# A change to a kernel

A Trainium2 kernel in raw Bass for eight cores. Each change is traced through the code before it is run; then its result is given, and at the end why.

## The inputs

The reference program's inputs, by name, type and shape, before any split over the cores:

~~~text
L0_attn_a_x: float32 [8, 2048, 1024]
L0_attn_a_Wq: float32 [1024, 1024]
L0_attn_a_Wk: float32 [1024, 1024]
L0_attn_a_Wv: float32 [1024, 1024]
L0_attn_b_norm1_w: float32 [1024]
L0_attn_b_Wq: float32 [1024, 1024]
L0_attn_b_Wk: float32 [1024, 1024]
L0_attn_b_Wv: float32 [1024, 1024]
L0_attn_b_beta_w: float32 [1024, 1]
L0_attn_b_beta_b: float32 [1]
L0_attn_b_Wo: float32 [1024, 1024]
L0_attn_b_alpha_logit: float32 [1024]
L0_attn_b_norm2_w: float32 [1024]
L0_attn_b_w_gate: float32 [1024, 2048]
L0_attn_b_w_up: float32 [1024, 2048]
L0_attn_b_w_down: float32 [2048, 1024]
L0_ffn_w_router: float32 [1024]
L0_ffn_W1: float32 [1024, 4096]
L0_ffn_b1: float32 [4096]
L0_ffn_W2: float32 [4096, 1024]
L0_ffn_b2: float32 [1024]
~~~

## The kernel

This version passes the check below. Parts that the changes do not touch are left out, as marked.

~~~python
import numpy as np
import ml_dtypes
from contextlib import ExitStack
import concourse.bass as bass
import concourse.mybir as mybir
from concourse.bass_utils import run_bass_kernel_spmd
F32 = mybir.dt.float32
BF16 = mybir.dt.bfloat16
I32 = mybir.dt.int32
AF = mybir.ActivationFunctionType
ALU = mybir.AluOpType
AX = mybir.AxisListType.X
BF = ml_dtypes.bfloat16
P = 128
B = 8
T = 2048
D = 1024
HID = 2048
FF = 4096
GAMMA = 0.96875
C2 = 256
NT = T // P
ND = D // P
# ... lines 24 to 34 stand in the diff
    c['ident32'] = np.eye(P, dtype=np.float32)
    c['ones32'] = np.ones((P, P), dtype=np.float32)
    jj = np.arange(P)[:, None]
    ii = np.arange(P)[None, :]
    c['mask_jle'] = (jj <= ii).astype(np.float32).astype(BF)
    c['mask_jlt'] = (jj < ii).astype(np.float32).astype(BF)
    c['eps_ln'] = np.full((P, 1), 1e-05, dtype=np.float32)
    c['eps_rms'] = np.full((P, 1), 1e-06, dtype=np.float32)
    mean_scale = [-1.0 if bi in DVE_STATS else -32.0 for bi in range(B)]
    c['mean_scale'] = np.tile(np.array(mean_scale, dtype=np.float32), (P, 1))
    return c
SIGNALS = [
    [('a_wv0', 16), ('ab_qmm', 8)],
    [('a_wv1', 16), ('ab_qev', 8)],
    [('a_wq', 16), ('ab_vecs', 80)],
    [('a_wk', 16), ('ab_wq_ld', 16)],
    [('a_wvsum_v', 1), ('ab_kev', 16)],
# ... lines 52 to 77 stand in the diff
    [('a_mmm', 8), ('ab_dldq', 128)],
    [('a_scan', 8), ('ab_dldv', 128)],
    [('a_prod', 16), ('ab_dGmm', 16)],
    [('a_xadd', 256), ('ab_wk_ld', 16)],
    [('ab_wv_ld', 16)],
    [('ab_wo_ld', 16)],
    [('ab_dVtr', 16)],
# ... lines 85 to 169 left out
    [('ld_c', 128)],
# ... lines 171 to 186 left out
class Mem:
    def __init__(self, nc, es):
        self.nc = nc
        self.es = es
    def sb(self, name, shape, dtype):
        return self.es.enter_context(self.nc.sbuf_tensor(name, list(shape), dtype))
    def ps(self, name, shape, dtype=F32):
        return self.es.enter_context(self.nc.psum_tensor(name, list(shape), dtype))
# ... lines 195 to 201 stand in the diff
        wD[nm] = nc.dram_tensor(nm, shape, F32, kind='ExternalInput').ap()
    cD = {}
    for nm, arr in consts.items():
        dt = BF16 if arr.dtype == BF else F32
        cD[nm] = nc.dram_tensor('c_' + nm, list(arr.shape), dt, kind='ExternalInput').ap()
    out = nc.dram_tensor('out', [T, D], F32, kind='ExternalOutput').ap()
    sel_dram = nc.dram_tensor('sel_dram', [T // 2, D], BF16)
    upd_dram = nc.dram_tensor('upd_dram', [T // 2, D], F32)
    y_dram = nc.dram_tensor('y_dram', [T, D], F32)
    q_dram = nc.dram_tensor('q_dram', [D, T], BF16)
    k_dram = nc.dram_tensor('k_dram', [T, D], BF16)
    vema_dram = nc.dram_tensor('vema_dram', [D, T], BF16)
    kv_scr = nc.dram_tensor('kv_scr', [2 * T, 2 * D], BF16)
# ... lines 215 to 223 stand in the diff
    for line in SIGNALS:
        h = b.es.enter_context(nc.semaphore(line[0][0]))
        base = 0
        for name, count in line:
            handles[name], bases[name], totals[name] = (h, base, count)
            base += count
    def sem(name):
        return handles[name]
    def at(name, count):
        return bases[name] + count
    def total(name):
        return totals[name]
    bc_reg = nc.gpsimd.alloc_register('bc_reg')
    x_tok = b.sb('x_tok', (P, NT * D), F32)
    cS = {}
    for nm, arr in consts.items():
        dt = BF16 if arr.dtype == BF else F32
        cS[nm] = b.sb('cs_' + nm, arr.shape, dt)
    st = {nm: b.sb('st_' + nm, (P, NT), F32) for nm in ['rstd', 'nmr']}
    bn12 = b.sb('st_bn12', (P, 12 * NT), F32)
    ag2 = b.sb('st_ag2', (P, 2 * NT), F32)
    yst = {nm: b.sb('yst_' + nm, (P, 129), F32) for nm in ['vsum']}
    yag = b.sb('yst_ag', (P, 256), F32)
    swv_tmp = b.sb('swv_tmp', (1, 1), F32)
    idx_tok = b.sb('idx_tok', (P, NT), I32)
    fb1_s = b.sb('fb1_s', (P, FF // P), F32)
# ... lines 250 to 262 stand in the diff
        return nc.alloc_sbuf_tensor_at(name, list(shape), dtype, offset=arena + int(kib * 1024))
    m_tok = at_kib('m_tok', (P, NT * D), BF16, 0)
    xln_fm = at_kib('xln_fm', (P, ND * T), BF16, 32)
    wbufA = at_kib('wbufA', (P, ND * D), BF16, 64)
    xb_buf_ = at_kib('xb_buf', (P, 2 * 2 * D), F32, 80)
    q_scr = xb_buf_[:, 0:T]
    prod_scr = xb_buf_[:, T:2 * T]
    tmp_buf_ = at_kib('tmp_buf', (P, 2 * 2 * D), F32, 96)
    rot_ = at_kib('rot', (P, 2 * D), BF16, 112)
    xln_rot = [rot_[:, 0:D], rot_[:, D:2 * D]]
    b2_bc = at_kib('b2_bc', (P, D), F32, 116)
    wvs_row = at_kib('wvs_row', (1, D), F32, 120)
# ... lines 275 to 297 left out
    fb2row = prod_scr[0:1, 0:D]
    rrow = wvs_row
    srow = q_scr[0:1, 0:T]
    def emit_attn_a():
        wv32 = at_kib('wv32', (P, ND * D), F32, 0)
        y_fm = at_kib('y_fm', (P, ND * T), BF16, 0)
# ... lines 304 to 320 stand in the diff
        yps = [es_ps.enter_context(nc.psum_tensor(f'yps{i}', [P, D], F32)) for i in range(2)]
        qps = es_ps.enter_context(nc.psum_tensor('qps', [P, D], F32))
        trq = es_ps.enter_context(nc.psum_tensor('trq', [P, D], BF16))
        try_ = es_ps.enter_context(nc.psum_tensor('try', [P, D], BF16))
        es_ps.close()
        es_ps = ExitStack()
# ... lines 327 to 343 stand in the diff
                s.dma_start(out=wv32[:, 4 * h * D:4 * (h + 1) * D].rearrange('p (k n) -> p k n', k=4),
                            in_=wD['aWv'].rearrange('(k p) n -> p k n', p=P)[:, 4 * h:4 * h + 4, :]).then_inc(sem(f'a_wv{h}'), 16)
# ... lines 346 to 355 stand in the diff
                            in_=x_all[bi:bi + 2, tt * P:(tt + 1) * P, :].rearrange('b p d -> p b d')).then_inc(sem(f'a_ld{k}'), 16)
        @blk.gpsimd
        def attn_a_gpsimd(g):
# ... lines 359 to 390 stand in the diff
            def stats(gi):
                js = [j for j in range(4) if 4 * (gi % 2) + j not in DVE_STATS]
                s.drain()
                for q, j in enumerate(js):
                    n = 4 * gi + j
                    u = unit_of(n)
                    s.wait_ge(sem(f'a_ld{u % NSLOT}'), at(f'a_ld{u % NSLOT}', 16 * (u // NSLOT + 1)))
                    s.activation(out=scr_s[:, q * D:(q + 1) * D], in_=x_tile(n), func=AF.Identity, scale=1.0 / (32.0 * D),
                                 accum_out=mv[:, 2 * n:2 * n + 1])
                s.drain()
                for q, j in enumerate(js):
                    n = 4 * gi + j
# ... lines 403 to 408 stand in the diff
                    s.drain()
                ii = s.activation(out=scr_s[:, dt % 3 * D:(dt % 3 + 1) * D], in_=wv32[:, dt * D:(dt + 1) * D], func=AF.Identity,
                                  accum_out=wvs_col[:, dt:dt + 1])
# ... lines 412 to 455 stand in the diff
                    t.wait_ge(sem('a_yev'), at('a_yev', tt))
                for dt in range(ND):
# ... lines 458 to 492 stand in the diff
                    t.wait_ge(sem('a_scan'), at('a_scan', c - 1))
                for nq in range(4):
                    for dt in range(ND):
                        ii = t.matmul(mps[c % 2][:, nq * 512:(nq + 1) * 512], lhsT=wk16[:, dt * D + c * P:dt * D + (c + 1) * P],
                                      rhs=y_fm[:, dt * T + nq * 512:dt * T + (nq + 1) * 512],
                                      start=(dt == 0), stop=(dt == ND - 1))
                ii.then_inc(sem('a_mmm'), 1)
        @blk.vector
        def attn_a_vector(v):
            v.wait_ge(sem('a_wv0'), at('a_wv0', 16))
# ... lines 503 to 562 stand in the diff
            v.tensor_reduce(out=wvs_mean, in_=qps[:, :], axis=AX, op=ALU.add)
            v.drain()
            v.tensor_scalar(out=wvs_mean, in0=wvs_mean, scalar1=-1.0 / D, scalar2=None, op0=ALU.mult)
            v.drain()
# ... lines 567 to 607 stand in the diff
                v.tensor_tensor_scan(out=sc[:, 1:T], data0=decay[:, 1:T], data1=mps[c % 2][:, 1:T], initial=0.0,
                                     op0=ALU.mult, op1=ALU.add).then_inc(sem('a_scan'), 1)
                v.drain()
                v.tensor_copy(sc[:, 0:1], sc[:, 1:2])
                v.drain()
                for side in range(2):
                    tt = c + side * (NT // 2)
                    v.tensor_tensor(out=x_tok[:, tt * D:(tt + 1) * D], in0=x_tok[:, tt * D:(tt + 1) * D],
                                    in1=sc[:, side::2], op=ALU.mult).then_inc(sem('a_prod'), 1)
    def bn_tile_hook(v, tt):
        v.drain()
        v.bn_stats(bn12[:, 12 * tt:12 * tt + 6], x_tok[:, tt * D:tt * D + 512])
        v.bn_stats(bn12[:, 12 * tt + 6:12 * tt + 12], x_tok[:, tt * D + 512:(tt + 1) * D])
    def emit_mod(inv, post_tile=None):
        V = f'v{inv}_'
        selv = sel_dram.ap()
        updv = upd_dram.ap()
        NQ4 = FF // D
        @blk.gpsimd
        def mod_gpsimd(g):
            g.wait_ge(sem('a_xadd'), at('a_xadd', total('a_xadd'))) if inv == 0 else (g.wait_ge(sem('ab_m_xadd'), at('ab_m_xadd', total('ab_m_xadd'))), g.wait_ge(sem('ab_pkadd'), at('ab_pkadd', total('ab_pkadd'))))
            g.dma_start(out=rrow[0:1, 0:D], in_=wD['f_router']).then_inc(sem(V + 'md_ldr'), 16)
            g.dma_start(out=w1buf[:, :].rearrange('p (k n) -> p k n', k=ND), in_=wD['fW1'].rearrange('(k p) n -> p k n', p=P)[:, :, 0:D]).then_inc(sem(V + 'md_ldw1'), 16)
            g.dma_start(out=w2buf[:, :].rearrange('p (k n) -> p k n', k=ND), in_=wD['fW2'].rearrange('(k p) n -> p k n', p=P)[:, 0:ND, :]).then_inc(sem(V + 'md_ldw2'), 16)
            if inv == 0:
                g.dma_start(out=fb1_s[:, :], in_=wD['fb1']).then_inc(sem('ld_fb1'), 16)
            g.dma_start(out=fb2row, in_=wD['fb2']).then_inc(sem(V + 'md_ldfb2'), 16)
# ... lines 635 to 638 left out
            for q in range(NQ4):
                if q + 1 < NQ4:
                    g.wait_ge(sem(V + 'h1_mm'), at(V + 'h1_mm', 8 * (q + 1)))
                    g.dma_start(out=w1buf[:, :].rearrange('p (k n) -> p k n', k=ND), in_=wD['fW1'].rearrange('(k p) n -> p k n', p=P)[:, :, (q + 1) * D:(q + 2) * D]).then_inc(sem(V + 'md_ldw1'), 16)
                for rt in range(8):
# ... lines 644 to 649 left out
                    if q > 0:
                        ii = g.dma_start(out=updv[rt * P:(rt + 1) * P, :], in_=stage_scr[par], accum_op=ALU.add)
# ... lines 652 to 654 left out
                if q + 1 < NQ4:
                    g.wait_ge(sem(V + 'h2_mm'), at(V + 'h2_mm', 8 * (q + 1)))
                    g.dma_start(out=w2buf[:, :].rearrange('p (k n) -> p k n', k=ND), in_=wD['fW2'].rearrange('(k p) n -> p k n', p=P)[:, (q + 1) * ND:(q + 2) * ND, :]).then_inc(sem(V + 'md_ldw2'), 16)
# ... lines 658 to 665 left out
        def mod_vector(v):
# ... lines 667 to 681 left out
            v.tensor_reduce(out=swv_tmp[0:1, 0:1], in_=rrow[0:1, :], axis=AX, op=ALU.add).then_inc(sem(V + 'sumr0'), 1)
# ... lines 683 to 712 left out
            v.tensor_scalar(out=msc_mw[:, :], in0=msc_rank[:, :], scalar1=float(T // 2), scalar2=None, op0=ALU.is_lt).then_inc(sem(V + 'rank'), 1)
# ... lines 714 to 767 left out
        def mod_scalar(s):
# ... lines 769 to 771 left out
            s.activation(out=st['rstd'][:, :], in_=st['rstd'][:, :], func=AF.Exp, scale=-0.5).then_inc(sem(V + 'rstd'), 1)
# ... lines 773 to 775 left out
            for tt in range(NT):
                if tt >= 2:
                    s.wait_ge(sem(f'{V}md_scat{(tt - 2) % 2}'), at(f'{V}md_scat{(tt - 2) % 2}', 16 * ((tt - 2) // 2 + 1)))
                s.activation(out=augb[tt % 2], in_=x_tok[:, tt * D:(tt + 1) * D], func=AF.Identity, scale=st['rstd'][:, tt:tt + 1], bias=st['nmr'][:, tt:tt + 1]).then_inc(sem(V + 'aug'), 1)
# ... lines 780 to 850 left out
        def mod_sync(s):
            s.wait_ge(sem(V + 'md_scat0'), at(V + 'md_scat0', total(V + 'md_scat0')))
            s.wait_ge(sem(V + 'md_scat1'), at(V + 'md_scat1', total(V + 'md_scat1')))
            s.dma_start(out=sel_tok[:, :].rearrange('p (c f) -> p c f', c=8), in_=sel_dram.ap().rearrange('(c p) f -> p c f', p=P)).then_inc(sem(V + 'md_selld'), 16)
# ... lines 855 to 897 left out
    ab_s1 = yag[:, 48:64]
# ... lines 899 to 908 left out
    def emit_attnb():
# ... lines 910 to 917 left out
        def attn_b_gpsimd(g):
            g.wait_ge(sem('v0_xadd'), at('v0_xadd', total('v0_xadd')))
            g.dma_start(out=n1w, in_=wD['b_n1']).then_inc(sem(V + 'vecs'), 16)
            g.dma_start(out=n2w, in_=wD['b_n2']).then_inc(sem(V + 'vecs'), 16)
            g.dma_start(out=alph, in_=wD['b_alpha']).then_inc(sem(V + 'vecs'), 16)
            g.dma_start(out=btw, in_=wD['b_betaw']).then_inc(sem(V + 'vecs'), 16)
            g.dma_start(out=swv_tmp[0:1, 0:1], in_=wD['b_betab']).then_inc(sem(V + 'vecs'), 16)
            g.dma_start(out=wbufA[:, :].rearrange('p (k n) -> p k n', k=ND), in_=wD['bWq'].rearrange('(k p) n -> p k n', p=P)).then_inc(sem(V + 'wq_ld'), 16)
# ... lines 926 to 933 left out
            g.dma_start(out=wbufA[:, :].rearrange('p (k n) -> p k n', k=ND), in_=wD['bWk'].rearrange('(k p) n -> p k n', p=P)).then_inc(sem(V + 'wk_ld'), 16)
            g.wait_ge(sem(V + 'kmm'), at(V + 'kmm', NT))
            g.dma_start(out=wbufA[:, :].rearrange('p (k n) -> p k n', k=ND), in_=wD['bWv'].rearrange('(k p) n -> p k n', p=P)).then_inc(sem(V + 'wv_ld'), 16)
            g.wait_ge(sem(V + 'vmm'), at(V + 'vmm', ND))
            g.dma_start(out=wbufA[:, :].rearrange('p (k n) -> p k n', k=ND), in_=wD['bWo'].rearrange('(k p) n -> p k n', p=P)).then_inc(sem(V + 'wo_ld'), 16)
            for k in range(NCK):
# ... lines 940 to 946 left out
                g.dma_start(out=kvscr[T + k * P:T + (k + 1) * P, :], in_=vtok_c[:, :]).then_inc(sem('ab_ovt'), 16)
# ... lines 948 to 958 left out
        def attn_b_vector(v):
# ... lines 960 to 978 left out
            v.tensor_scalar(out=ab_eb[:, :], in0=ab_asig[:, :], scalar1=-1.0, scalar2=1.0, op0=ALU.mult, op1=ALU.add).then_inc(sem(V + 'eb'), 1)
            hfm = xfm16[:, :].rearrange('p (dt t) -> p dt t', dt=ND)
            for tt in range(NT):
# ... lines 982 to 987 left out
                v.tensor_scalar(out=x_tok[:, tt * D:(tt + 1) * D], in0=x_tok[:, tt * D:(tt + 1) * D], scalar1=ab_s1[:, tt:tt + 1], scalar2=ab_nb[:, tt:tt + 1], op0=ALU.mult, op1=ALU.add).then_inc(sem(V + 'xl'), 1)
# ... lines 989 to 1096 left out
                        v.tensor_tensor(out=Mst[kp][:, 0:P], in0=cS['ident16'][:, :], in1=A2c[:, 0:P], op=ALU.subtract)
                        v.tensor_scalar(out=Mst[kp][:, P:C2], in0=A2c[:, P:C2], scalar1=-1.0, scalar2=None, op0=ALU.mult)
                        v.memset(Mst[kp][:, C2:C2 + P], 0.0)
                        v.tensor_tensor(out=Mst[kp][:, C2 + P:2 * C2], in0=cS['ident16'][:, :], in1=A2c[:, C2 + P:2 * C2], op=ALU.subtract)
# ... lines 1101 to 1110 left out
            for k in range(NCK):
# ... lines 1112 to 1149 left out
                for tm in range(2):
                    tt = 2 * k + tm
                    for nh in range(2):
                        src = psR[:, nh * 512:(nh + 1) * 512] if tm == 0 else psA[nh][:, 0:512]
                        v.tensor_tensor(out=x_tok[:, tt * D + nh * 512:tt * D + (nh + 1) * 512], in0=src, in1=x_tok[:, tt * D + nh * 512:tt * D + (nh + 1) * 512], op=ALU.add).then_inc(sem(V + 'dWo_ev'), 1)
        @blk.scalar
        def attn_b_scalar(s):
# ... lines 1157 to 1166 left out
            s.activation(out=ab_rstd[:, :], in_=ab_q2[:, :], func=AF.Exp, scale=-0.5).then_inc(sem(V + 'rstd'), 1)
# ... lines 1168 to 1178 left out
            for tt in range(NT):
# ... lines 1180 to 1182 left out
                s.activation(out=xln_rot[tt % 2], in_=x_tok[:, tt * D:(tt + 1) * D], func=AF.Identity, scale=asc[:, tt:tt + 1], bias=bsc[:, tt:tt + 1]).then_inc(sem(V + 'hem'), 1)
# ... lines 1184 to 1411 left out
        def attn_b_sync(s):
            for k in range(ND):
                s.wait_ge(sem(V + 'qev'), at(V + 'qev', k + 1))
                s.dma_start(out=q_dram[k * P:(k + 1) * P, :], in_=qkst[k % 2]).then_inc(sem(V + f'qst{k % 2}'), 16)
            for tt in range(NT):
                s.wait_ge(sem(V + 'kev'), at(V + 'kev', tt + 1))
                s.dma_start(out=k_dram[tt * P:(tt + 1) * P, :], in_=qkst[tt % 2][:, 0:1024]).then_inc(sem(V + f'kst{tt % 2}'), 16)
            for k in range(ND):
                s.wait_ge(sem(V + 'vscan'), at(V + 'vscan', k + 1))
                s.dma_start(out=vema_dram[k * P:(k + 1) * P, :], in_=qkst[k % 2]).then_inc(sem(V + f'vst{k % 2}'), 16)
# ... lines 1422 to 1427 left out
            for k in range(NCK):
# ... lines 1429 to 1436 left out
                s.dma_start(out=ktokP[k % 2].rearrange('p (tm d) -> p tm d', tm=2), in_=k_dram[k * C2:(k + 1) * C2, :].rearrange('(tm p) d -> p tm d', p=P)).then_inc(sem(V + 'dldk'), 16)
                s.dma_start(out=qP[k % 2].rearrange('p (dt t) -> p dt t', dt=ND), in_=q_dram[:, k * C2:(k + 1) * C2].rearrange('(dt p) t -> p dt t', p=P)).then_inc(sem(V + 'dldq'), 16)
                s.dma_start(out=vfmP[k % 2].rearrange('p (dt t) -> p dt t', dt=ND), in_=vema_dram[:, k * C2:(k + 1) * C2].rearrange('(dt p) t -> p dt t', p=P)).then_inc(sem(V + 'dldv'), 16)
# ... lines 1440 to 1447 left out
            for k in range(NCK):
# ... lines 1449 to 1462 left out
                s.dma_start(out=ktokS.rearrange('p (tm d) -> p tm d', tm=2), in_=k_dram[k * C2:(k + 1) * C2, :].rearrange('(tm p) d -> p tm d', p=P)).then_inc(sem('ab_ikt'), 16)
                s.dma_start(out=qS.rearrange('p (dt t) -> p dt t', dt=ND), in_=q_dram[:, k * C2:(k + 1) * C2].rearrange('(dt p) t -> p dt t', p=P)).then_inc(sem('ab_iq'), 16)
                s.dma_start(out=vtokS, in_=kvscr[T + k * P:T + (k + 1) * P, :]).then_inc(sem('ab_ivt'), 16)
# ... lines 1466 to 1470 left out
    def emit_mlp():
# ... lines 1472 to 1475 left out
        def mlp_vector(v):
# ... lines 1477 to 1487 left out
            v.tensor_tensor(out=ab_ms[:, :], in0=ab_ms[:, :], in1=ag2[:, 1::2], op=ALU.add).then_inc(sem(V + 'm_ms'), 1)
# ... lines 1489 to 1493 left out
            for fh in range(2):
# ... lines 1495 to 1501 left out
                for tb in range(NTB):
# ... lines 1503 to 1510 left out
                    for ttl in range(4):
# ... lines 1512 to 1514 left out
                        for nh in range(2):
                            src = psA[4 + ttl % 2][:, 0:512] if nh == 0 else psR[:, ttl % 2 * 512:ttl % 2 * 512 + 512]
                            v.tensor_tensor(out=x_tok[:, tt * D + nh * 512:tt * D + (nh + 1) * 512], in0=src, in1=x_tok[:, tt * D + nh * 512:tt * D + (nh + 1) * 512], op=ALU.add).then_inc(sem(V + 'm_xadd'), 1)
            v.drain()
            for tt in range(NT):
                v.wait_ge(sem(V + f'pk{tt % 2}'), at(V + f'pk{tt % 2}', 16 * (tt // 2 + 1)))
                v.drain()
                v.tensor_tensor(out=x_tok[:, tt * D:(tt + 1) * D], in0=pk_st[tt % 2], in1=x_tok[:, tt * D:(tt + 1) * D], op=ALU.add).then_inc(sem(V + 'pkadd'), 1)
                bn_tile_hook(v, tt)
        @blk.scalar
        def mlp_scalar(s):
# ... lines 1526 to 1528 left out
            s.activation(out=ab_rstd[:, :], in_=ab_rstd[:, :], func=AF.Exp, scale=-0.5).then_inc(sem(V + 'm_rstd'), 1)
            s.drain()
            for tt in range(NT):
                if tt >= 2:
                    s.wait_ge(sem(V + 'm_hev'), at(V + 'm_hev', 2 * (tt - 1)))
                s.activation(out=xln_rot[tt % 2], in_=x_tok[:, tt * D:(tt + 1) * D], func=AF.Identity, scale=ab_rstd[:, tt:tt + 1]).then_inc(sem(V + 'm_hem'), 1)
# ... lines 1535 to 1584 left out
        def mlp_gpsimd(g):
            for fh in range(2):
# ... lines 1587 to 1590 left out
                g.dma_start(out=wg_buf[:, :].rearrange('p (k n) -> p k n', k=ND), in_=wD['b_gate'].rearrange('(k p) n -> p k n', p=P)[:, :, fh * D:(fh + 1) * D]).then_inc(sem(V + f'wg{fh}'), 16)
# ... lines 1592 to 1596 left out
                g.dma_start(out=wu_buf[:, :].rearrange('p (k n) -> p k n', k=ND), in_=wD['b_up'].rearrange('(k p) n -> p k n', p=P)[:, :, fh * D:(fh + 1) * D]).then_inc(sem(V + f'wu{fh}'), 16)
# ... lines 1598 to 1602 left out
                g.dma_start(out=wd_buf[:, :].rearrange('p (k n) -> p k n', k=ND), in_=wD['b_down'].rearrange('(k p) n -> p k n', p=P)[:, fh * ND:(fh + 1) * ND, :]).then_inc(sem(V + f'wd{fh}'), 16)
        @blk.sync
        def mlp_sync(s):
            s.wait_ge(sem(V + 'm_xadd'), at(V + 'm_xadd', total(V + 'm_xadd')))
            s.wait_ge(sem(V + 'm_dmm'), at(V + 'm_dmm', total(V + 'm_dmm')))
            for tt in range(NT):
                if tt >= 2:
                    s.wait_ge(sem(V + 'pkadd'), at(V + 'pkadd', tt - 1))
                s.dma_start(out=pk_st[tt % 2], in_=y_dram[tt * P:(tt + 1) * P, :]).then_inc(sem(V + f'pk{tt % 2}'), 16)
# ... lines 1612 to 1617 left out
    def final_store(g):
        ov_ = out.rearrange('(tt p) d -> p tt d', p=P)
        xv_ = x_tok[:, :].rearrange('p (tt d) -> p tt d', tt=NT)
        for j in range(4):
            g.wait_ge(sem('v1_xadd'), at('v1_xadd', 4 * (j + 1)))
            g.dma_start(out=ov_[:, 4 * j:4 * j + 4, :], in_=xv_[:, 4 * j:4 * j + 4, :]).then_inc(sem('st_out'), 16)
        g.wait_ge(sem('st_out'), at('st_out', total('st_out')))
_CACHE = {}
def kernel(L0_attn_a_x, L0_attn_a_Wq, L0_attn_a_Wk, L0_attn_a_Wv, L0_attn_b_norm1_w, L0_attn_b_Wq, L0_attn_b_Wk, L0_attn_b_Wv, L0_attn_b_beta_w, L0_attn_b_beta_b, L0_attn_b_Wo, L0_attn_b_alpha_logit, L0_attn_b_norm2_w, L0_attn_b_w_gate, L0_attn_b_w_up, L0_attn_b_w_down, L0_ffn_w_router, L0_ffn_W1, L0_ffn_b1, L0_ffn_W2, L0_ffn_b2):
    x = np.ascontiguousarray(np.asarray(L0_attn_a_x, dtype=np.float32))
    consts = build_consts()
# ... lines 1629 to 1641 stand in the diff
~~~

## The check

Each version is built for the chip and then run in the instruction-level simulator with its race detector on. The run must end, and the outputs must be finite and agree with the reference within bounds. A version can fail by a data race, a semaphore race, a deadlock, NaN or inf, wrong values, a read of memory that it has not written, or a refusal by the build. The simulator fills memory that was never written with NaN and refuses most reads of bytes that still belong to an earlier tile. The race detector takes semaphore waits and drains, with what follows from them, as order. Queue order serves between TensorE's matmuls and transposes, except in the row-tile case below; on another engine it does not order a compute instruction's write after an earlier compute instruction's read, whatever the distance. It also counts as data races, when nothing orders them, two engines on one PSUM bank and 32-partition quadrant, reads included; two matmuls from different row tiles of one tiling mode into one bank and quadrant; and two Pool instructions in which different Q7 cores both read or both write the same 16 partitions, the cores being counted from each operand's start partition. A wait on an engine's compute instruction covers its earlier compute instructions. Most reads of SBUF or PSUM bytes last written under another tensor's name are refused, padding included.

## Change 1, to the kernel above

~~~diff
--- before.py
+++ after.py
@@ -24,11 +24,10 @@
 NDC = T // C2
 GELU_A = float(2.0 * np.sqrt(2.0 / np.pi))
 GELU_C = 0.044715
-DVE_STATS = (3, 7)
-DVE_ROWS = (6, 7)
+DVE_STATS = (0, 4)
 NGRP = 2 * NT
 NUNIT = 4 * NT
-NSLOT = 6
+NSLOT = 8
 def build_consts():
     c = {}
     c['ident16'] = np.eye(P, dtype=np.float32).astype(BF)
@@ -52,26 +51,26 @@
     [('a_wvsum_s', 1), ('ab_m_dmm', 32)],
     [('a_wvdiag', 1), ('ab_pkadd', 16)],
     [('a_wvmm', 1), ('ab_m_xadd', 64)],
-    [('a_ld0', 176), ('ab_dWo_mm', 8)],
-    [('a_ld1', 176), ('ab_dKtr', 16)],
-    [('a_ld2', 176), ('ab_dKtr_ev', 16)],
-    [('a_ld3', 176), ('ab_bev', 1)],
-    [('a_ld4', 160), ('ab_kss', 16)],
-    [('a_ld5', 160), ('ab_krec', 16)],
-    [('a_ownld', 128), ('ab_park', 64)],
-    [('a_ownvar', 8), ('ab_kssm', 16)],
-    [('a_ownrstd', 8), ('ab_s1', 1)],
-    [('a_ownnmr', 8), ('ab_q2v', 1)],
+    [('a_ld0', 128), ('ab_dWo_mm', 8)],
+    [('a_ld1', 128), ('ab_dKtr', 16)],
+    [('a_ld2', 128), ('ab_dKtr_ev', 16)],
+    [('a_ld3', 128), ('ab_bev', 1)],
+    [('a_ld4', 128), ('ab_kss', 16)],
+    [('a_ld5', 128), ('ab_krec', 16)],
+    [('ab_park', 64)],
+    [('a_ld6', 128), ('ab_kssm', 16)],
+    [('a_ld7', 128), ('ab_s1', 1)],
+    [('ab_q2v', 1)],
     [('a_ownln', 16), ('ab_asig', 1)],
     [('a_owntr', 16), ('ab_eb', 1)],
     [('a_ownev', 16), ('ab_xl', 16)],
-    [('a_qmm', 32), ('ab_qst0', 64)],
-    [('a_qev', 32), ('ab_qst1', 64)],
+    [('a_qmm', 16), ('ab_qst0', 64)],
+    [('a_qev', 16), ('ab_qst1', 64)],
     [('a_stat', 32), ('ab_kst0', 128)],
     [('a_coef', 32), ('ab_kst1', 128)],
-    [('a_diag', 32), ('ab_btwn', 1)],
-    [('a_ymm', 32), ('ab_bbmm', 1)],
-    [('a_rows', 16), ('ab_bsig', 1)],
+    [('a_diag', 128), ('ab_btwn', 1)],
+    [('a_ymm', 64), ('ab_bbmm', 1)],
+    [('ab_bsig', 1)],
     [('a_ysum', 16), ('ab_vst0', 64)],
     [('a_ytr', 16), ('ab_vst1', 64)],
     [('a_yev', 16), ('ab_dldk', 128)],
@@ -195,7 +194,6 @@
 def build_nc():
     consts = build_consts()
     nc = bass.Bass('TRN2', target_bir_lowering=False)
-    x_own = nc.dram_tensor('x_own', [T, D], F32, kind='ExternalInput').ap()
     x_all = nc.dram_tensor('x_all', [B, T, D], F32, kind='ExternalInput').ap()
     wD = {}
     for nm, shape in [('aWq', [D, D]), ('aWk', [D, D]), ('aWv', [D, D]), ('f_router', [1, D]), ('fW1', [D, FF]), ('fb1', [P, FF // P]), ('fW2', [FF, D]), ('fb2', [1, D]), ('b_n1', [P, D // P]), ('bWq', [D, D]), ('bWk', [D, D]), ('bWv', [D, D]), ('b_betaw', [P, D // P]), ('b_betab', [1, 1]), ('bWo', [D, D]), ('b_alpha', [P, D // P]), ('b_n2', [P, D // P]), ('b_gate', [D, HID]), ('b_up', [D, HID]), ('b_down', [HID, D])]:
@@ -215,9 +213,9 @@
     es = ExitStack()
     with es:
         b = Mem(nc, es)
-        emit(b, consts, cD, wD, x_own, x_all, out, sel_dram, upd_dram, y_dram, q_dram, k_dram, vema_dram, kv_scr)
+        emit(b, consts, cD, wD, x_all, out, sel_dram, upd_dram, y_dram, q_dram, k_dram, vema_dram, kv_scr)
     return nc
-def emit(b, consts, cD, wD, x_own, x_all, out, sel_dram, upd_dram, y_dram, q_dram, k_dram, vema_dram, kv_scr):
+def emit(b, consts, cD, wD, x_all, out, sel_dram, upd_dram, y_dram, q_dram, k_dram, vema_dram, kv_scr):
     nc = b.nc
     blk = b.es.enter_context(nc.Block())
     handles, bases, totals = ({}, {}, {})
@@ -250,13 +248,13 @@
     mv = b.sb('a_mv', (P, 2 * B * NT), F32)
     dotw = b.sb('a_dotw', (P, B * NT), F32)
     coef = b.sb('a_coef', (P, B * NT), F32)
-    inv4 = b.sb('a_inv4', (P, 8), F32)
+    inv4 = b.sb('a_inv4', (P, 4), F32)
     aw8 = b.sb('a_aw8', (P, 2 * B), F32)
     nbias = b.sb('a_nbias', (P, NT), F32)
-    obn = b.sb('a_obn', (P, 24), F32)
-    oag = b.sb('a_oag', (P, 4), F32)
-    orst = b.sb('a_orst', (P, 2), F32)
-    onmr = b.sb('a_onmr', (P, 2), F32)
+    orst = b.sb('a_orst', (P, NT), F32)
+    onmr = b.sb('a_onmr', (P, NT), F32)
+    nmean = b.sb('a_nmean', (P, NT), F32)
+    inv8 = b.sb('a_inv8', (P, B * NT), F32)
     sbn = b.sb('a_sbn', (P, 12), F32)
     arena = (nc.sbuf_base + 31) // 32 * 32
     def at_kib(name, shape, dtype, kib):
@@ -304,17 +302,16 @@
         wq16 = at_kib('wq16', (P, ND * D), BF16, 32)
         wk16 = at_kib('wk16', (P, ND * D), BF16, 32)
         ring = at_kib('ring', (P, 2 * NSLOT * D), F32, 48)
+        wvd = at_kib('wvd', (P, D), F32, 32)
         s_fm = at_kib('s_fm', (P, 2 * T), F32, 64)
         decay = at_kib('decay', (P, T), F32, 80)
-        wvs_bc = at_kib('wvs_bc', (P, D), F32, 96)
-        own = at_kib('own', (P, 2 * D), F32, 100)
-        ownln = at_kib('ownln', (P, 2 * D), BF16, 108)
-        ownfm = at_kib('ownfm', (P, D), BF16, 112)
-        ysum = at_kib('ysum', (P, D), F32, 114)
-        y16 = at_kib('y16', (P, D), BF16, 118)
-        scr_s = at_kib('scr_s', (P, 3 * D), BF16, 118 + 10)
-        scr_v = at_kib('scr_v', (P, 2 * D), BF16, 120)
-        diag = at_kib('diag', (P, 2 * 4 * P), F32, 124)
+        wvs_bc = at_kib('wvs_bc', (P, D), F32, 112)
+        ownln = at_kib('ownln', (P, D), BF16, 116)
+        ownfm = at_kib('ownfm', (P, D), BF16, 118)
+        y16 = at_kib('y16', (P, D), BF16, 120)
+        scr_v = at_kib('scr_v', (P, 2 * D), BF16, 122)
+        diag = at_kib('diag', (P, B * P), F32, 126)
+        scr_s = at_kib('scr_s', (P, 3 * D), BF16, 130)
         wvs_col = yag[:, 0:ND]
         wvs_mean = yag[:, ND:ND + 1]
         es_ps = ExitStack()
@@ -327,17 +324,13 @@
         mps = [es_ps.enter_context(nc.psum_tensor(f'mps{i}', [P, T], F32)) for i in range(2)]
         es_ps.close()
         y_fm3 = y_fm[:, :].rearrange('p (dt t) -> p dt t', dt=ND)
-        own_v = x_own.rearrange('(tt p) d -> p tt d', p=P)
         def x_tile(n):
             slot = n % (2 * NSLOT)
             return ring[:, slot * D:(slot + 1) * D]
         def unit_of(n):
             return n // 2
-        def diag_of(g, j):
-            at_ = (g % 2) * 4 + j
-            return diag[:, at_ * P:(at_ + 1) * P]
-        def rows_on_pe(g):
-            return 4 if g % 2 == 0 else 2
+        def diag_of(n):
+            return diag[:, n % B * P:(n % B + 1) * P]
         @blk.sync
         def attn_a_sync(s):
             for h in range(2):
@@ -346,10 +339,9 @@
             for u in range(NUNIT):
                 if u >= NSLOT:
                     old = u - NSLOT
-                    if old % 4 == 3:
-                        s.wait_ge(sem('a_rows'), at('a_rows', old // 4 + 1))
-                    else:
-                        s.wait_ge(sem('a_ymm'), at('a_ymm', old // 2 + 1))
+                    s.wait_ge(sem('a_ymm'), at('a_ymm', old + 1))
+                    if old % 4 == 0:
+                        s.wait_ge(sem('a_ownln'), at('a_ownln', old // 4 + 1))
                 tt, bi = u // 4, 2 * (u % 4)
                 k = u % NSLOT
                 s.dma_start(out=ring[:, 2 * k * D:2 * (k + 1) * D].rearrange('p (q d) -> p q d', q=2),
@@ -359,32 +351,25 @@
             g.reg_mov(bc_reg, T // 2 - 1)
             for nm in consts:
                 g.dma_start(out=cS[nm][:, :], in_=cD[nm]).then_inc(sem('ld_c'), 16)
-            g.dma_start(out=own[:, :].rearrange('p (q d) -> p q d', q=2), in_=own_v[:, 0:2, :]).then_inc(sem('a_ownld'), 16)
-            g.wait_ge(sem('a_wv1'), at('a_wv1', 16))
+            g.wait_ge(sem('a_wvmm'), at('a_wvmm', 1))
             g.dma_start(out=wq16[:, :].rearrange('p (k n) -> p k n', k=ND),
                         in_=wD['aWq'].rearrange('(k p) n -> p k n', p=P)).then_inc(sem('a_wq'), 16)
-            for tt in range(NT):
-                for gi in (2 * tt, 2 * tt + 1):
-                    g.wait_ge(sem('a_coef'), at('a_coef', gi + 1))
-                    if gi >= 2:
-                        g.wait_ge(sem('a_ymm'), at('a_ymm', gi - 1))
-                    for j in range(rows_on_pe(gi)):
-                        ii = g.tensor_scalar(out=diag_of(gi, j), in0=cS['ident32'][:, :],
-                                             scalar1=coef[:, 4 * gi + j:4 * gi + j + 1], scalar2=1.0, op0=ALU.mult, op1=ALU.mult)
-                    ii.then_inc(sem('a_diag'), 1)
-                if tt + 1 < NT // 2:
-                    g.wait_ge(sem('a_ownln'), at('a_ownln', 2 * (tt + 1)))
-                    g.dma_start(out=own[:, :].rearrange('p (q d) -> p q d', q=2),
-                                in_=own_v[:, 2 * tt + 2:2 * tt + 4, :]).then_inc(sem('a_ownld'), 16)
-                if tt == NT // 2:
-                    g.wait_ge(sem('a_qmm'), at('a_qmm', 2 * NT))
-                    g.dma_start(out=wk16[:, :].rearrange('p (k n) -> p k n', k=ND),
-                                in_=wD['aWk'].rearrange('(k p) n -> p k n', p=P)).then_inc(sem('a_wk'), 16)
+            for gi in range(NGRP):
+                g.wait_ge(sem('a_coef'), at('a_coef', gi + 1))
+                for j in range(4):
+                    n = 4 * gi + j
+                    if gi >= 2 and j % 2 == 0:
+                        g.wait_ge(sem('a_ymm'), at('a_ymm', unit_of(n - B) + 1))
+                    g.tensor_scalar(out=diag_of(n), in0=cS['ident32'][:, :], scalar1=coef[:, n:n + 1], scalar2=1.0,
+                                    op0=ALU.mult, op1=ALU.mult).then_inc(sem('a_diag'), 1)
+            g.wait_ge(sem('a_qmm'), at('a_qmm', NT))
+            g.dma_start(out=wk16[:, :].rearrange('p (k n) -> p k n', k=ND),
+                        in_=wD['aWk'].rearrange('(k p) n -> p k n', p=P)).then_inc(sem('a_wk'), 16)
             for i in range(NT):
                 c, side = divmod(i, 2)
                 tt = c + side * (NT // 2)
                 g.wait_ge(sem('a_prod'), at('a_prod', i + 1))
-                g.dma_start(out=x_tok[:, tt * D:(tt + 1) * D], in_=x_own[tt * P:(tt + 1) * P, :],
+                g.dma_start(out=x_tok[:, tt * D:(tt + 1) * D], in_=x_all[0, tt * P:(tt + 1) * P, :],
                             accum_op=ALU.add).then_inc(sem('a_xadd'), 16)
         @blk.scalar
         def attn_a_scalar(s):
@@ -403,6 +388,22 @@
                     ii = s.activation(out=scr_s[:, q * D:(q + 1) * D], in_=x_tile(n), func=AF.Square, scale=-1.0 / 32.0,
                                       bias=mv[:, 2 * n:2 * n + 1], accum_out=mv[:, 2 * n + 1:2 * n + 2])
                 ii.then_inc(sem('a_stat'), 1)
+            def own_norm(tt):
+                s.wait_ge(sem('a_coef'), at('a_coef', 2 * tt + 1))
+                s.activation(out=orst[:, tt:tt + 1], in_=inv8[:, B * tt:B * tt + 1], func=AF.Sqrt)
+                s.drain()
+                s.activation(out=onmr[:, tt:tt + 1], in_=nmean[:, tt:tt + 1], func=AF.Identity, scale=orst[:, tt:tt + 1])
+                s.drain()
+                if tt >= 1:
+                    s.wait_ge(sem('a_owntr'), at('a_owntr', tt))
+                s.activation(out=ownln[:, :], in_=x_tile(B * tt), func=AF.Identity, scale=orst[:, tt:tt + 1],
+                             bias=onmr[:, tt:tt + 1]).then_inc(sem('a_ownln'), 1)
+            def q_evict(tt):
+                s.wait_ge(sem('a_qmm'), at('a_qmm', tt + 1))
+                for h in range(2):
+                    ii = s.activation(out=x_tok[:, tt * D + h * 512:tt * D + (h + 1) * 512],
+                                      in_=qps[:, h * 512:(h + 1) * 512], func=AF.Identity)
+                ii.then_inc(sem('a_qev'), 1)
             s.wait_ge(sem('a_wv1'), at('a_wv1', 16))
             for dt in range(4, ND):
                 if dt == ND - 1:
@@ -412,44 +413,51 @@
             ii.then_inc(sem('a_wvsum_s'), 1)
             for tt in range(NT):
                 stats(2 * tt)
-                if tt < NT // 2:
-                    s.wait_ge(sem('a_ownvar'), at('a_ownvar', tt + 1))
-                    s.wait_ge(sem('ld_c'), at('ld_c', total('ld_c')))
-                    s.activation(out=orst[:, :], in_=oag[:, 1::2], func=AF.Ln, bias=cS['eps_ln'][:, :])
-                    s.drain()
-                    s.activation(out=orst[:, :], in_=orst[:, :], func=AF.Exp, scale=-0.5).then_inc(sem('a_ownrstd'), 1)
-                    s.wait_ge(sem('a_ownnmr'), at('a_ownnmr', tt + 1))
-                    for q in range(2):
-                        if tt >= 1:
-                            s.wait_ge(sem('a_owntr'), at('a_owntr', 2 * (tt - 1) + q + 1))
-                        s.activation(out=ownln[:, q * D:(q + 1) * D], in_=own[:, q * D:(q + 1) * D], func=AF.Identity,
-                                     scale=orst[:, q:q + 1], bias=onmr[:, q:q + 1]).then_inc(sem('a_ownln'), 1)
                 stats(2 * tt + 1)
-                if tt < NT // 2:
-                    for i in range(4):
-                        to, h = 2 * tt + i // 2, i % 2
-                        s.wait_ge(sem('a_qmm'), at('a_qmm', 4 * tt + i + 1))
-                        s.activation(out=x_tok[:, to * D + h * 512:to * D + (h + 1) * 512],
-                                     in_=qps[:, h * 512:(h + 1) * 512], func=AF.Identity).then_inc(sem('a_qev'), 1)
+                if tt >= 1:
+                    q_evict(tt - 1)
+                own_norm(tt)
+            q_evict(NT - 1)
         @blk.tensor
         def attn_a_tensor(t):
             t.wait_ge(sem('ld_c'), at('ld_c', total('ld_c')))
             t.wait_ge(sem('a_wvdiag'), at('a_wvdiag', 1))
             for dt in range(ND):
-                ii = t.matmul(qps[:, dt * P:(dt + 1) * P], lhsT=cS['ones32'][:, :], rhs=ysum[:, dt * P:(dt + 1) * P],
+                ii = t.matmul(qps[:, dt * P:(dt + 1) * P], lhsT=cS['ones32'][:, :], rhs=wvd[:, dt * P:(dt + 1) * P],
                               start=True, stop=True)
             ii.then_inc(sem('a_wvmm'), 1)
             def y_rows(gi):
                 tt = gi // 2
-                t.wait_ge(sem('a_diag'), at('a_diag', gi + 1))
                 if gi % 2 == 0 and tt >= 2:
                     t.wait_ge(sem('a_ysum'), at('a_ysum', tt - 1))
-                for j in range(rows_on_pe(gi)):
-                    bi = 4 * (gi % 2) + j
+                for j in range(4):
+                    n = 4 * gi + j
+                    t.wait_ge(sem('a_diag'), at('a_diag', n + 1))
                     for h in range(2):
-                        ii = t.matmul(yps[tt % 2][:, h * 512:(h + 1) * 512], lhsT=diag_of(gi, j),
-                                      rhs=x_tile(4 * gi + j)[:, h * 512:(h + 1) * 512], start=(bi == 0), stop=(bi == 5))
-                ii.then_inc(sem('a_ymm'), 1)
+                        ii = t.matmul(yps[tt % 2][:, h * 512:(h + 1) * 512], lhsT=diag_of(n),
+                                      rhs=x_tile(n)[:, h * 512:(h + 1) * 512], start=(n % B == 0), stop=(n % B == B - 1))
+                    if j % 2 == 1:
+                        ii.then_inc(sem('a_ymm'), 1)
+            def own_project(tt):
+                t.wait_ge(sem('a_ownln'), at('a_ownln', tt + 1))
+                if tt >= 1:
+                    t.wait_ge(sem('a_ownev'), at('a_ownev', tt))
+                for dt in range(ND):
+                    ii = t.transpose(out=trq[:, dt * P:(dt + 1) * P], in_=ownln[:, dt * P:(dt + 1) * P],
+                                     identity=cS['ident16'][:, :])
+                ii.then_inc(sem('a_owntr'), 1)
+                if tt == 0:
+                    t.wait_ge(sem('a_wq'), at('a_wq', 16))
+                    t.wait_ge(sem('a_coef'), at('a_coef', 1))
+                else:
+                    t.wait_ge(sem('a_qev'), at('a_qev', tt))
+                t.wait_ge(sem('a_ownev'), at('a_ownev', tt + 1))
+                for h in range(2):
+                    for dt in range(ND):
+                        ii = t.matmul(qps[:, h * 512:(h + 1) * 512], lhsT=ownfm[:, dt * P:(dt + 1) * P],
+                                      rhs=wq16[:, dt * D + h * 512:dt * D + (h + 1) * 512],
+                                      start=(dt == 0), stop=(dt == ND - 1))
+                ii.then_inc(sem('a_qmm'), 1)
             def y_transpose(tt):
                 t.wait_ge(sem('a_ysum'), at('a_ysum', tt + 1))
                 if tt >= 1:
@@ -458,35 +466,17 @@
                     ii = t.transpose(out=try_[:, dt * P:(dt + 1) * P], in_=y16[:, dt * P:(dt + 1) * P],
                                      identity=cS['ident16'][:, :])
                 ii.then_inc(sem('a_ytr'), 1)
-            for tt in range(NT):
+            y_rows(0)
+            for tt in range(1, NT):
+                y_rows(2 * tt - 1)
+                own_project(tt - 1)
+                y_transpose(tt - 1)
                 y_rows(2 * tt)
-                if tt >= 1:
-                    y_transpose(tt - 1)
-                if tt < NT // 2:
-                    if tt == 0:
-                        t.wait_ge(sem('a_wq'), at('a_wq', 16))
-                    for q in range(2):
-                        i = 2 * tt + q
-                        t.wait_ge(sem('a_ownln'), at('a_ownln', i + 1))
-                        if i >= 1:
-                            t.wait_ge(sem('a_ownev'), at('a_ownev', i))
-                        for dt in range(ND):
-                            ii = t.transpose(out=trq[:, dt * P:(dt + 1) * P],
-                                             in_=ownln[:, q * D + dt * P:q * D + (dt + 1) * P], identity=cS['ident16'][:, :])
-                        ii.then_inc(sem('a_owntr'), 1)
-                        t.wait_ge(sem('a_ownev'), at('a_ownev', i + 1))
-                        for h in range(2):
-                            if i >= 1:
-                                t.wait_ge(sem('a_qev'), at('a_qev', 2 * (i - 1) + h + 1))
-                            for dt in range(ND):
-                                ii = t.matmul(qps[:, h * 512:(h + 1) * 512], lhsT=ownfm[:, dt * P:(dt + 1) * P],
-                                              rhs=wq16[:, dt * D + h * 512:dt * D + (h + 1) * 512],
-                                              start=(dt == 0), stop=(dt == ND - 1))
-                            ii.then_inc(sem('a_qmm'), 1)
-                y_rows(2 * tt + 1)
+            y_rows(2 * NT - 1)
+            own_project(NT - 1)
             y_transpose(NT - 1)
             t.wait_ge(sem('a_yev'), at('a_yev', NT))
-            t.wait_ge(sem('a_qev'), at('a_qev', 2 * NT))
+            t.wait_ge(sem('a_qev'), at('a_qev', NT))
             t.wait_ge(sem('a_wk'), at('a_wk', 16))
             for c in range(ND):
                 if c >= 2:
@@ -503,60 +493,61 @@
             for dt in range(4):
                 ii = v.tensor_reduce(out=wvs_col[:, dt:dt + 1], in_=wv32[:, dt * D:(dt + 1) * D], axis=AX, op=ALU.add)
             ii.then_inc(sem('a_wvsum_v'), 1)
-            def own_stats(o):
-                v.wait_ge(sem('a_ownld'), at('a_ownld', 16 * (o + 1)))
-                for q in range(2):
-                    for h in range(2):
-                        v.bn_stats(obn[:, 12 * q + 6 * h:12 * q + 6 * h + 6], own[:, q * D + h * 512:q * D + (h + 1) * 512])
-                v.drain()
-                if o >= 1:
-                    v.wait_ge(sem('a_ownln'), at('a_ownln', 2 * o))
-                for q in range(2):
-                    ii = v.bn_aggr(oag[:, 2 * q:2 * q + 2], obn[:, 12 * q:12 * q + 12])
-                ii.then_inc(sem('a_ownvar'), 1)
             def tiles(gi):
                 for j in range(4):
                     n = 4 * gi + j
                     u = unit_of(n)
                     v.wait_ge(sem(f'a_ld{u % NSLOT}'), at(f'a_ld{u % NSLOT}', 16 * (u // NSLOT + 1)))
-                    v.scalar_tensor_tensor(out=scr_v[:, j % 2 * D:(j % 2 + 1) * D], in0=x_tile(n), scalar=1.0, in1=wvs_bc[:, :], op0=ALU.mult, op1=ALU.mult,
-                                           accum_out=dotw[:, n:n + 1])
+                    v.scalar_tensor_tensor(out=scr_v[:, j % 2 * D:(j % 2 + 1) * D], in0=x_tile(n), scalar=1.0, in1=wvs_bc[:, :],
+                                           op0=ALU.mult, op1=ALU.mult, accum_out=dotw[:, n:n + 1])
                     if 4 * (gi % 2) + j in DVE_STATS:
                         v.bn_stats(sbn[:, 0:6], x_tile(n)[:, 0:512])
                         v.bn_stats(sbn[:, 6:12], x_tile(n)[:, 512:1024])
-                        v.drain()
-                        v.bn_aggr(mv[:, 2 * n:2 * n + 2], sbn[:, :])
                     elif j == 1:
                         v.drain()
+                        v.bn_aggr(mv[:, 8 * gi:8 * gi + 2], sbn[:, :])
                 v.drain()
             def coefs(gi):
                 c0 = 4 * gi
                 v.wait_ge(sem('a_stat'), at('a_stat', gi + 1))
                 v.tensor_scalar(out=inv4[:, 0:4], in0=mv[:, 2 * c0 + 1:2 * c0 + 8:2], scalar1=1e-05, scalar2=None, op0=ALU.add)
-                v.drain()
-                v.reciprocal(out=inv4[:, 4:8], in_=inv4[:, 0:4])
-                v.drain()
-                v.tensor_tensor(out=coef[:, c0:c0 + 4], in0=dotw[:, c0:c0 + 4], in1=inv4[:, 4:8],
+                if gi % 2 == 0:
+                    tt = gi // 2
+                    v.tensor_scalar(out=nmean[:, tt:tt + 1], in0=mv[:, 2 * c0:2 * c0 + 1], scalar1=-1.0, scalar2=None, op0=ALU.mult)
+                v.drain()
+                v.reciprocal(out=inv8[:, c0:c0 + 4], in_=inv4[:, 0:4])
+                v.drain()
+                v.tensor_tensor(out=coef[:, c0:c0 + 4], in0=dotw[:, c0:c0 + 4], in1=inv8[:, c0:c0 + 4],
                                 op=ALU.mult).then_inc(sem('a_coef'), 1)
                 v.drain()
+            def mean_term(tt):
+                c0 = B * tt
+                v.tensor_tensor(out=aw8[:, 0:B], in0=coef[:, c0:c0 + B], in1=cS['mean_scale'][:, :], op=ALU.mult)
+                v.drain()
+                v.scalar_tensor_tensor(out=aw8[:, B:2 * B], in0=mv[:, 2 * c0:2 * c0 + 16:2], scalar=1.0, in1=aw8[:, 0:B],
+                                       op0=ALU.mult, op1=ALU.mult, accum_out=nbias[:, tt:tt + 1])
+            def own_evict(tt):
+                v.wait_ge(sem('a_owntr'), at('a_owntr', tt + 1))
+                if tt >= 1:
+                    v.wait_ge(sem('a_qmm'), at('a_qmm', tt))
+                v.tensor_copy(ownfm[:, :], trq[:, :]).then_inc(sem('a_ownev'), 1)
             def y_finish(tt):
-                v.wait_ge(sem('a_ymm'), at('a_ymm', 2 * tt + 2))
+                v.wait_ge(sem('a_ymm'), at('a_ymm', 4 * (tt + 1)))
                 if tt >= 1:
                     v.wait_ge(sem('a_ytr'), at('a_ytr', tt))
+                v.drain()
                 for h in range(2):
-                    ii = v.scalar_tensor_tensor(out=y16[:, h * 512:(h + 1) * 512], in0=yps[tt % 2][:, h * 512:(h + 1) * 512],
-                                                scalar=nbias[:, tt:tt + 1], in1=ysum[:, h * 512:(h + 1) * 512],
-                                                op0=ALU.add, op1=ALU.add)
+                    ii = v.tensor_scalar(out=y16[:, h * 512:(h + 1) * 512], in0=yps[tt % 2][:, h * 512:(h + 1) * 512],
+                                         scalar1=nbias[:, tt:tt + 1], scalar2=None, op0=ALU.add)
                 ii.then_inc(sem('a_ysum'), 1)
             def y_evict(tt):
                 v.wait_ge(sem('a_ytr'), at('a_ytr', tt + 1))
                 v.tensor_copy(y_fm3[:, :, tt * P:(tt + 1) * P],
                               try_[:, :].rearrange('p (dt t) -> p dt t', dt=ND)).then_inc(sem('a_yev'), 1)
-            own_stats(0)
             v.wait_ge(sem('a_wvsum_s'), at('a_wvsum_s', 1))
             v.wait_ge(sem('ld_c'), at('ld_c', total('ld_c')))
             for dt in range(ND):
-                ii = v.tensor_scalar(out=ysum[:, dt * P:(dt + 1) * P], in0=cS['ident32'][:, :], scalar1=wvs_col[:, dt:dt + 1],
+                ii = v.tensor_scalar(out=wvd[:, dt * P:(dt + 1) * P], in0=cS['ident32'][:, :], scalar1=wvs_col[:, dt:dt + 1],
                                      scalar2=None, op0=ALU.mult)
             ii.then_inc(sem('a_wvdiag'), 1)
             v.wait_ge(sem('a_wvmm'), at('a_wvmm', 1))
@@ -567,41 +558,21 @@
             v.tensor_scalar(out=wvs_bc[:, :], in0=qps[:, :], scalar1=wvs_mean, scalar2=None, op0=ALU.add)
             v.drain()
             for tt in range(NT):
-                if 1 <= tt < NT // 2:
-                    own_stats(tt)
                 tiles(2 * tt)
+                coefs(2 * tt)
                 if tt >= 1:
+                    own_evict(tt - 1)
                     y_finish(tt - 1)
-                coefs(2 * tt)
-                if tt < NT // 2:
-                    v.wait_ge(sem('a_ownrstd'), at('a_ownrstd', tt + 1))
-                    v.scalar_tensor_tensor(out=onmr[:, :], in0=oag[:, 0::2], scalar=-1.0, in1=orst[:, :],
-                                           op0=ALU.mult, op1=ALU.mult).then_inc(sem('a_ownnmr'), 1)
                 tiles(2 * tt + 1)
-                if tt < NT // 2:
-                    v.wait_ge(sem('a_owntr'), at('a_owntr', 2 * tt + 1))
-                    if tt >= 1:
-                        v.wait_ge(sem('a_qmm'), at('a_qmm', 4 * tt))
-                    v.tensor_copy(ownfm[:, :], trq[:, :]).then_inc(sem('a_ownev'), 1)
                 if tt >= 1:
                     y_evict(tt - 1)
                 coefs(2 * tt + 1)
-                c0 = B * tt
-                v.tensor_tensor(out=aw8[:, 0:B], in0=coef[:, c0:c0 + B], in1=cS['mean_scale'][:, :], op=ALU.mult)
-                v.tensor_scalar(out=ysum[:, :], in0=x_tile(c0 + 6), scalar1=coef[:, c0 + 6:c0 + 7], scalar2=None, op0=ALU.mult)
-                v.drain()
-                v.scalar_tensor_tensor(out=aw8[:, B:2 * B], in0=mv[:, 2 * c0:2 * c0 + 16:2], scalar=1.0, in1=aw8[:, 0:B],
-                                       op0=ALU.mult, op1=ALU.mult, accum_out=nbias[:, tt:tt + 1])
-                v.scalar_tensor_tensor(out=ysum[:, :], in0=x_tile(c0 + 7), scalar=coef[:, c0 + 7:c0 + 8], in1=ysum[:, :],
-                                       op0=ALU.mult, op1=ALU.add).then_inc(sem('a_rows'), 1)
-                v.drain()
-                if tt < NT // 2:
-                    v.wait_ge(sem('a_owntr'), at('a_owntr', 2 * tt + 2))
-                    v.wait_ge(sem('a_qmm'), at('a_qmm', 4 * tt + 2))
-                    v.tensor_copy(ownfm[:, :], trq[:, :]).then_inc(sem('a_ownev'), 1)
-            v.memset(decay[:, :], GAMMA)
+                mean_term(tt)
+            own_evict(NT - 1)
             y_finish(NT - 1)
             y_evict(NT - 1)
+            v.memset(decay[:, :], GAMMA)
+            v.drain()
             for c in range(ND):
                 sc = s_fm[:, (c % 2) * T:(c % 2 + 1) * T]
                 v.wait_ge(sem('a_mmm'), at('a_mmm', c + 1))
@@ -1629,13 +1600,13 @@
     if 'nc' not in _CACHE:
         _CACHE['nc'] = build_nc()
     nc = _CACHE['nc']
-    common = {'x_all': x, 'aWq': np.ascontiguousarray(L0_attn_a_Wq, dtype=np.float32), 'aWk': np.ascontiguousarray(L0_attn_a_Wk, dtype=np.float32), 'aWv': np.ascontiguousarray(L0_attn_a_Wv, dtype=np.float32), 'f_router': np.ascontiguousarray(L0_ffn_w_router, dtype=np.float32).reshape(1, D), 'fW1': np.ascontiguousarray(L0_ffn_W1, dtype=np.float32), 'fb1': np.ascontiguousarray(np.asarray(L0_ffn_b1, dtype=np.float32).reshape(FF // P, P).T), 'fW2': np.ascontiguousarray(L0_ffn_W2, dtype=np.float32), 'fb2': np.ascontiguousarray(L0_ffn_b2, dtype=np.float32).reshape(1, D), 'b_n1': np.ascontiguousarray(np.asarray(L0_attn_b_norm1_w, dtype=np.float32).reshape(D // P, P).T), 'bWq': np.ascontiguousarray(L0_attn_b_Wq, dtype=np.float32), 'bWk': np.ascontiguousarray(L0_attn_b_Wk, dtype=np.float32), 'bWv': np.ascontiguousarray(L0_attn_b_Wv, dtype=np.float32), 'b_betaw': np.ascontiguousarray(np.asarray(L0_attn_b_beta_w, dtype=np.float32).reshape(D // P, P).T), 'b_betab': np.ascontiguousarray(L0_attn_b_beta_b, dtype=np.float32).reshape(1, 1), 'bWo': np.ascontiguousarray(L0_attn_b_Wo, dtype=np.float32), 'b_alpha': np.ascontiguousarray(np.asarray(L0_attn_b_alpha_logit, dtype=np.float32).reshape(D // P, P).T), 'b_n2': np.ascontiguousarray(np.asarray(L0_attn_b_norm2_w, dtype=np.float32).reshape(D // P, P).T), 'b_gate': np.ascontiguousarray(L0_attn_b_w_gate, dtype=np.float32), 'b_up': np.ascontiguousarray(L0_attn_b_w_up, dtype=np.float32), 'b_down': np.ascontiguousarray(L0_attn_b_w_down, dtype=np.float32)}
+    common = {'aWq': np.ascontiguousarray(L0_attn_a_Wq, dtype=np.float32), 'aWk': np.ascontiguousarray(L0_attn_a_Wk, dtype=np.float32), 'aWv': np.ascontiguousarray(L0_attn_a_Wv, dtype=np.float32), 'f_router': np.ascontiguousarray(L0_ffn_w_router, dtype=np.float32).reshape(1, D), 'fW1': np.ascontiguousarray(L0_ffn_W1, dtype=np.float32), 'fb1': np.ascontiguousarray(np.asarray(L0_ffn_b1, dtype=np.float32).reshape(FF // P, P).T), 'fW2': np.ascontiguousarray(L0_ffn_W2, dtype=np.float32), 'fb2': np.ascontiguousarray(L0_ffn_b2, dtype=np.float32).reshape(1, D), 'b_n1': np.ascontiguousarray(np.asarray(L0_attn_b_norm1_w, dtype=np.float32).reshape(D // P, P).T), 'bWq': np.ascontiguousarray(L0_attn_b_Wq, dtype=np.float32), 'bWk': np.ascontiguousarray(L0_attn_b_Wk, dtype=np.float32), 'bWv': np.ascontiguousarray(L0_attn_b_Wv, dtype=np.float32), 'b_betaw': np.ascontiguousarray(np.asarray(L0_attn_b_beta_w, dtype=np.float32).reshape(D // P, P).T), 'b_betab': np.ascontiguousarray(L0_attn_b_beta_b, dtype=np.float32).reshape(1, 1), 'bWo': np.ascontiguousarray(L0_attn_b_Wo, dtype=np.float32), 'b_alpha': np.ascontiguousarray(np.asarray(L0_attn_b_alpha_logit, dtype=np.float32).reshape(D // P, P).T), 'b_n2': np.ascontiguousarray(np.asarray(L0_attn_b_norm2_w, dtype=np.float32).reshape(D // P, P).T), 'b_gate': np.ascontiguousarray(L0_attn_b_w_gate, dtype=np.float32), 'b_up': np.ascontiguousarray(L0_attn_b_w_up, dtype=np.float32), 'b_down': np.ascontiguousarray(L0_attn_b_w_down, dtype=np.float32)}
     for nm, arr in consts.items():
         common['c_' + nm] = np.ascontiguousarray(arr)
     in_maps = []
     for c in range(B):
         m = dict(common)
-        m['x_own'] = np.ascontiguousarray(x[c])
+        m['x_all'] = np.ascontiguousarray(np.concatenate([x[c:c + 1], x[:c], x[c + 1:]]))
         in_maps.append(m)
     res = run_bass_kernel_spmd(nc, in_maps, core_ids=list(range(B)))
     return np.stack([np.asarray(res.results[c]['out']) for c in range(B)], axis=0)
~~~

### Trace

1. The diff, hunk by hunk.
- Constants: `DVE_STATS` becomes (0, 4), `DVE_ROWS` goes, `NSLOT` becomes 8.
- `SIGNALS`: new totals for a_ld0..7, a_qmm, a_qev, a_diag and a_ymm; a_rows and the a_own{ld,var,rstd,nmr} signals go.
- `x_own` goes; `x_all` is rotated so that index 0 is the core's own batch.
- Small tiles: `obn` and `oag` go, `nmean` and `inv8` come, `orst` and `onmr` widen.
- Arena: ring 48–112 KiB, `wvd` at 32, the rest at 112–136.
- Sync: the ring is released on a_ymm and a_ownln.
- Pool: one `a_diag` per tile; wq waits for a_wvmm.
- Scalar: `own_norm` and `q_evict`.
- Tensor: `own_project`, all eight rows on PE.
- Vector: `own_stats` and the row sums go; `mean_term` and `own_evict` come.
- Host: input maps.

2. Semaphore totals. a_ymm takes two increments per group over 32 groups, 64. a_diag takes 128. Units are 4·16 = 64 over 8 slots, 8 each, 8·16 = 128. a_qmm, a_qev, a_ownln, a_owntr and a_ownev take 16 each. All match `SIGNALS`, so the later `ab_` bases hold.

3. Space in bytes, with 32-byte rounding. x_tok is 65536. Constants are 256+512+512+256+256+32+32+32 = 1888. Others: st 128, bn12 768, ag2 128, vsum 544, yag 1024, swv 32, idx 64, fb1 128, mv 1024, dotw 512, coef 512, inv4 32, aw8/nbias/orst/onmr/nmean 320, inv8 512, sbn 64, which make 5792. The base is 73216. The arena ends with scr_s at 130+6 = 136 KiB = 139264. The sum is 212480 against 224−16 KiB, about 208 KiB. That leaves a few hundred bytes, tight but inside; anything the builder reserves beforehand is not shown.

4. Ring reuse. Unit 8 (slot 0) waits for a_ymm ≥ 1 and, as old = 0, a_ownln ≥ 1. The PE read of unit 0 follows a_diag, which follows a_coef 1, which follows the drain in `tiles(0)` and a_stat 1. So the Vector, Scalar, PE and own_norm readers are all covered. Middle trip: unit 28 has old = 20 and waits for a_ymm 21 and a_ownln 6; `own_norm(5)` reads x_tile(40), unit 20. This is right. Last: unit 60 has old = 52 and waits for a_ownln 14; tile 104 belongs to tt = 13.

5. Diag slots. Tile n writes slot n%8 after `a_ymm` reaches unit_of(n−8)+1, tested for even j, and covers both tiles of the unit. n = 8 waits for 1, n = 127 is covered by n = 126's wait for 60. PE waits for n+1. The slots are safe.

6. Could the engines deadlock? For tt = 1 PE runs y_rows(1), own_project(0), y_transpose(0), y_rows(2). own_project needs a_ownln 1, given after stats(1) and coef 1. It then needs a_ownev 1, given by Vector after coefs(2), which needs stats(2) on Scalar and units 4 and 5, loaded without any release. y_finish(0) needs a_ymm 4, from y_rows(0) and (1), already done. q_evict(0) follows stats(3), which needs units 6 and 7. At tt = 2, units 8 and 9 need a_ymm 2 and a_ownln 1; unit 12 needs a_ownln 2, which needs a_qmm 1. No wait points forward. Last trip: own_project(15) needs a_ownln 16 and a_ownev 16, and Vector's own_evict(15) waits only for a_owntr 16 and a_qmm 15. There is no cycle.

7. Statistics. j = 0 runs bn_stats; at j = 1 a drain comes and then `v.bn_aggr(mv[:, 8 * gi:8 * gi + 2], sbn[:, :])`, columns 2n for n = 4gi. Scalar takes j = 1, 2, 3 with scaled means; mean_scale is −1 for 0 and 4 and −32 elsewhere. nmean is the negative true mean, orst = sqrt(1/(var+eps)). The values agree with the layer norm. The rotation puts the own batch at 0, and the sum over batches does not depend on order beyond rounding.

8. Decay overlays 80–88 KiB, which is ring slots 8 and 9; own_norm(15) reads slot 120%16 = 8. Does the memset race with it? `own_evict(NT - 1)` waits for a_owntr 16, which follows a_ownln 16. y_finish(15) waits for a_ymm 64. The memset is ordered.

9. PSUM. yps occupies four banks, qps two, trq and try one each. qps: PE's first projection waits for `a_coef` 1, after Vector has read qps for wvs_bc; later ones wait for a_qev. trq is guarded by a_ownev and try by a_yev. mps starts after a_yev 16 and a_qev 16. No bank conflict appears.

10. Removed block `own_stats(0)`. Its contents were a wait for a_ownld, four bn_stats, then `v.drain()`, a bn_aggr pair and an increment. It stood between two Vector sequences. The first is `ii = v.tensor_reduce(out=wvs_col[:, dt:dt + 1], ...)` for dt 0 to 3, with `ii.then_inc(sem('a_wvsum_v'), 1)`. The second is `v.tensor_scalar(out=wvd[...], ..., scalar1=wvs_col[:, dt:dt + 1], ...)`. Does anything else order the write of wvs_col[0:4] before that read? Vector's lines between are now only `v.wait_ge(sem('a_wvsum_s'), ...)` and the ld_c wait.

11. Could a_wvsum_s carry the order back? Scalar's prologue waits for a_wv1, runs dt 4..7 with `s.drain()` at dt = 7, and increments a_wvsum_s. It does not wait for a_wvsum_v. Pool waits for a_wvmm, which comes after the read; sync's printed body has no such wait, and PE waits for ld_c and a_wvdiag. The ld_c DMAs are issued by Pool without waiting for Vector. So a_wvsum_v has an increment and no wait, and neither remaining wait follows from the reductions. The Trainium skill's VectorE page states that the pipeline flush does not make a same-engine read-after-write safe, with a [P,1] `tensor_reduce` result used as the next op's scalar as the measured stale case; a semaphore is what is needed. Here dt = 0..3 of wvs_col are read with no drain or own-semaphore wait after their writes.

12. Remaining Vector orders. y_finish gained a drain before reading nbias; coefs drains between its steps; mean_term starts after the coefs drain; wvd to PE goes through a_wvdiag. wq16 overwrites wvd only after a_wvmm. These hold.

13. Ranking. The missing order on wvs_col lies in the prologue, is met on every schedule and is an unordered write and read of SBUF. The space margin of a few hundred bytes is the only earlier risk, and its sum fits. The forecast is a data race report on wvs_col (in yag) between the Vector `tensor_reduce` and the Vector `tensor_scalar`.

Verdict before the run: it fails with a data race (chance of passing: 6 in 100).

### Result

The version failed with a data race.

~~~text
RaceCondition: Single-core race (core 0)
READ(yst_ag) without proper synchronization with prior op WRITE(yst_ag) which is DVE instruction #1, but this READ is only synchronized with DVE instructions through #0.
Prior Instruction I-2276 : DVE TensorReduce out=[dt.float32@yst_ag_set:[[256, 128], [1, 1]]] in=[dt.float32@wv32_52_set:[[8192, 128], [1, 1024]]] op=AluOpType.add axis=AxisListType.X 
Current Instruction I-2282 : DVE TensorScalarPtr out=[dt.float32@wvd_57_set:[[1024, 128], [1, 128]]] in=[dt.float32@cs_ident32_set:[[128, 128], [1, 128]], dt.float32@yst_ag_set:[[256, 128], [1, 1]]] op0=AluOpType.mult reverse0=False op1=AluOpType.bypass reverse1=False apply_transpose=False is_tensor_scalar_addr=False is_scalar_tensor_tensor=False is_tensor_tensor_scan=False negate_second_output=False 
  F
~~~

## Trying a fix

Steps 10 and 11 found this fault. I-2276 is a Vector `tensor_reduce` into `wvs_col` (`yst_ag`), DVE #1; I-2282 is the `wvd` `tensor_scalar` reading it, synchronized only through #0. The message is cut after "F". A Vector drain before the `wvd` loop must replace the one in `own_stats(0)`.

~~~diff
--- before.py
+++ after.py
@@ -545,4 +545,5 @@
                 v.tensor_copy(y_fm3[:, :, tt * P:(tt + 1) * P],
                               try_[:, :].rearrange('p (dt t) -> p dt t', dt=ND)).then_inc(sem('a_yev'), 1)
+            v.drain()
             v.wait_ge(sem('a_wvsum_s'), at('a_wvsum_s', 1))
             v.wait_ge(sem('ld_c'), at('ld_c', total('ld_c')))
~~~

The drain orders all four reductions before any `wvd` read; columns 4 to 7 keep their order through `a_wvsum_s`. It changes no semaphore count and no space, and it waits on no other engine, so it cannot close a cycle. The remaining risk is a second fault that this early report hid, in the reused ring, the PSUM hand-offs or a left-out line. The printed waits and drains for those recount correctly, so passing is likely. Chance of passing: 88 in 100.

The patched version passed the check.

The run confirms the missing order on `wvs_col` and shows no second fault in the simulator; the patched version was not run on a chip. The drain cures the fault and keeps the whole change. "A Vector drain before the `wvd` loop must replace" is too strong: `v.wait_ge(sem('a_wvsum_v'), at('a_wvsum_v', 1))` there would supply the order too.

## Why change 1 failed

The deciding rule comes from the check and the message: a Vector read needs a wait or drain after the write, and queue order does not count. Before the change, the `v.drain()` inside `own_stats(0)` protected these lines.

The chip is unclear. The Trainium skill's VectorE page measures stale reads when the very next op uses the reduced scalar, and says that one intervening DVE op removes them. Here each pair has three between. That page also says that AWS's compiler wants a semaphore for such a read. This was not run on a chip.

The trace in hindsight. Steps 10 and 11 decided it. Step 11 is false in "a semaphore is what is needed": the VectorE page says that a semaphore, one intervening DVE op or forced strict ordering each removes the stale read, and each pair here has three ops between (3 − dt reduces, dt `tensor_scalar`s). The measured next-op case is therefore not this code's. The space sum recounts to 212480 bytes, and the patched version's pass settles the doubt about the space margin, as well as the ring, diagonal, PSUM and deadlock doubts in the simulator.

To carry over. When a block is removed from an engine's stream, list its drains as well as its waits, and check each access before it against each access after it on that engine wherever both touch the same bytes and at least one is a write; a wait on another engine's semaphore helps only if that increment follows from the earlier access.
